# A change to a kernel

A Trainium2 kernel in raw Bass. Each change is traced through the code before it is run; then its result is given, and at the end why.

## The inputs

From the reference program:

~~~python
kernel_name = 'mk_xattn_ffn_d2_seqx_r4_55fe3f'
~~~

The reference program's inputs, by name, type and shape:

~~~text
x: float32 [4, 1024, 256]
ctx_1024: float32 [4, 64, 256]
mask_Bx1xSxS2_ik0: int32 [4, 1, 1024, 64]
L0_xattn_Wq: float32 [256, 256]
L0_xattn_bq: float32 [256]
L0_xattn_Wk: float32 [256, 256]
L0_xattn_bk: float32 [256]
L0_xattn_Wv: float32 [256, 256]
L0_xattn_bv: float32 [256]
L0_xattn_Wo: float32 [256, 256]
L0_xattn_bo: float32 [256]
L0_ffn_q_w: float32 [256, 256]
L0_ffn_k_w: float32 [256, 256]
L0_ffn_v_w: float32 [256, 256]
L0_ffn_out_w: float32 [256, 256]
L0_ffn_gate_w: float32 [256, 256]
L0_ffn_gate_b: float32 [256]
L0_ffn_scale_w: float32 [16, 16]
L0_ffn_n1_g: float32 [256]
L0_ffn_n1_b: float32 [256]
L0_ffn_n2_g: float32 [256]
L0_ffn_n2_b: float32 [256]
L0_ffn_moe_gate_w: float32 [256, 8]
L0_ffn_moe_gate_b: float32 [8]
L0_ffn_w1: float32 [8, 256, 512]
L0_ffn_b1: float32 [8, 512]
L0_ffn_ln_g: float32 [8, 512]
L0_ffn_ln_b: float32 [8, 512]
L0_ffn_w2: float32 [8, 512, 256]
L0_ffn_b2: float32 [8, 256]
L0_ffn_res_scale: float32 [8]
L1_xattn_Wq: float32 [256, 256]
L1_xattn_bq: float32 [256]
L1_xattn_Wk: float32 [256, 256]
L1_xattn_bk: float32 [256]
L1_xattn_Wv: float32 [256, 256]
L1_xattn_bv: float32 [256]
L1_xattn_Wo: float32 [256, 256]
L1_xattn_bo: float32 [256]
L1_ffn_Wg: float32 [8, 256]
L1_ffn_W1: float32 [8, 512, 256]
L1_ffn_W2: float32 [8, 256, 512]
L1_ffn_W3: float32 [8, 512, 256]
~~~

## The kernel

This version passes the check below. Parts that the changes do not touch are left out, as marked.

~~~python
import concourse.bass as bass
from concourse import mybir
from contextlib import ExitStack
fp32 = mybir.dt.float32
bf16 = mybir.dt.bfloat16
i32 = mybir.dt.int32
u32 = mybir.dt.uint32
ALU = mybir.AluOpType
ACT = mybir.ActivationFunctionType
X = mybir.AxisListType.X
ds = bass.ds
P = 128
B, S, D = 4, 1024, 256
# ... lines 14 to 17 left out
TOKENS = B * S
TILES = TOKENS // P
CT = 4
CW = CT * P
CHUNKS = TOKENS // CW
# ... lines 23 to 36 left out
            def _(pool):
                first = 0
                for i, number in enumerate(self.numbers):
                    if i + 1 == len(self.numbers) or self.numbers[i + 1] != number + 1:
                        pool.sem_clear(range(self.numbers[first], number + 1))
                        first = i + 1
    def sb(self, name, shape, dt=fp32):
        return self.ctx.enter_context(self.nc.sbuf_tensor(self.prefix + name, shape, dt))
    def ps(self, name, shape):
        return self.ctx.enter_context(self.nc.psum_tensor(self.prefix + name, shape, fp32))
    def sem(self, name):
        semaphore = self.ctx.enter_context(self.nc.semaphore(self.prefix + name))
        self.numbers.append(semaphore.num)
        return semaphore
def bc(ap, axis, shape):
    return ap.unsqueeze(axis).broadcast_to(shape)
# ... lines 53 to 59 left out
        self.w, self.loaded, self.issued = w, kit.sem("loaded"), False
# ... lines 61 to 73 left out
def cross_attention(nc, x_sb, ident, eps_pow, headmask, context, mask, name):
    masked, rest_loaded = mask is not None, context.x_rest_loaded
    wts, ctxT, bqk, bv, bo = context.wts, context.ctxT, context.bqk, context.bv, context.bo
    with ExitStack() as ctx:
        kit = Kit(nc, ctx, name + "_")
        sb, ps, sem = kit.sb, kit.ps, kit.sem
# ... lines 80 to 89 left out
        stats, mv = sb("stats", [P, CT, 6]), sb("mv", [P, CT, 2])
        var, rstd = sb("var", [P, CT]), sb("rstd", [P, CT])
# ... lines 92 to 106 left out
        stats_done, ln_stats, var_done, rstd_ready = sem("stats_done"), sem("ln_stats"), sem("var_done"), sem("rstd_ready")
# ... lines 108 to 125 left out
        with nc.Block() as block:
            @block.sync
            def _(sp):
                if not context.issued:
                    context.issue(sp)
                if masked:
                    sp.dma_start(mask_i[:], mask.rearrange("(t p) k -> p t k", p=P)).then_inc(mask_loaded, 16)
            @block.vector
            def _(dve):
# ... lines 135 to 200 left out
                def add_residual(c):
                    dve.wait_ge(bo_added, c + 1)
                    for bank in range(2):
                        dve.wait_ge(y_psum, 2 * c + bank + 1)
                        xs = x_sb[:, ds(CT * c + 2 * bank, 2), :]
# ... lines 206 to 226 left out
            def _(pool):
# ... lines 228 to 234 left out
                def norm_chunk(c, more):
# ... lines 236 to 240 left out
                    xs = x_sb[:, ds(CT * c, CT), :]
# ... lines 242 to 262 left out
            def _(act):
# ... lines 264 to 268 left out
                def evacuate_qT(c, half):
                    act.wait_ge(q_psum, 2 * c + half + 1)
                    nc.scalar.activation(qT[:, half, ds(CW * c, CW)], q_banks[half], ACT.Identity,
                                         bias=bqk[:, 0, half:half + 1]).then_inc(qT_ready, 1)
# ... lines 273 to 307 left out
                for half in range(HALVES):
                    act.wait_ge(k_psum, half + 1)
                    nc.scalar.activation(kT[:, half], front[:, half, 0:B * SC], ACT.Identity,
                                         bias=bqk[:, 1, half:half + 1]).then_inc(k_made, 1)
# ... lines 312 to 320 left out
            def _(pe):
# ... lines 322 to 395 left out
                pe.wait_ge(context.loaded, context.count)
# ... lines 397 to 410 left out
                pe.wait_ge(qT_ready, 2 * CHUNKS)
# ... lines 412 to 421 left out
KROWS = len(PAIRS) * DK
MROWS = 2
GH = 4
GROUPS = B * H // GH
KT = S // P
VW = DK + 1
UNITS = GROUPS * 2
def self_projections(nc, x_sb, src_sb, ident, eps_pow, w, q_parts, k_parts, v_dram):
    with ExitStack() as ctx:
        kit = Kit(nc, ctx, "sp_")
        sb, ps, sem = kit.sb, kit.ps, kit.sem
# ... lines 433 to 436 left out
        stats, mv = sb("stats", [P, CT, 6]), sb("mv", [P, CT, 2])
        var, rstd = sb("var", [P, CT]), sb("rstd", [P, CT])
# ... lines 439 to 446 left out
        loaded, blk_made = sem("loaded"), sem("blk_made")
        stats_done, ln_stats, var_done, rstd_ready = sem("stats_done"), sem("ln_stats"), sem("var_done"), sem("rstd_ready")
# ... lines 449 to 468 left out
        with nc.Block() as block:
            @block.sync
            def _(sp):
                sp.dma_start(wts[:], w["ffn_qkv"].rearrange("f (k p) n -> p f k n", p=P)).then_inc(loaded, 16)
                sp.dma_start(swcol[:], w["scale_w"]).then_inc(loaded, 16)
                q_runs = ((0, 3, 0, False), (3, 2, 0, False), (5, 1, 0, False))
                k_runs = ((0, 3, 0, True), (3, 2, 1, True), (5, 1, 2, True))
                def store(i, par):
# ... lines 477 to 480 left out
                    for parts, dram, ready, stored, runs in ((kpart, k_parts, k3, k_stored, k_runs),
                                                             (qpart, q_parts, q3, q_stored, q_runs)):
# ... lines 483 to 495 left out
            def _(dve):
                dve.wait_ge(loaded, 32)
                for half in range(HALVES):
                    nc.vector.tensor_tensor(swblk[:, half].rearrange("p (h d) -> p h d", d=DK),
                                            bc(w["headmask"][:], 2, [P, HH, DK]),
                                            bc(swcol[:, half:half + 1].broadcast_to([P, HH]), 2, [P, HH, DK]),
                                            ALU.mult).then_inc(blk_made, 1)
                for i in range(2):
                    nc.vector.memset(vt[i][:, :, :, :, DK:], 1.0).then_inc(blk_made, 1)
                def layernorm(c):
                    for t in range(CT):
                        nc.vector.bn_stats(stats[:, t], x_sb[:, ds(CT * c + t, 1), :]).then_inc(stats_done, 1)
                    if later(c, 1):
                        dve.wait_ge(var_done, c)
                        dve.wait_ge(xn_ready, CT * c)
                    passed(dve, stats_done, CT * (c + 1), turnstile)
                    for t in range(CT):
                        nc.vector.bn_aggr(mv[:, t], stats[:, t]).then_inc(ln_stats, 1)
                def ln_apply(c):
                    dve.wait_ge(rstd_ready, c + 1)
# ... lines 516 to 520 left out
                    for t in range(CT):
                        nc.vector.tensor_scalar(xn[:, t], x_sb[:, ds(CT * c + t, 1), :], mv[:, t, 0:1], rstd[:, t:t + 1],
                                                ALU.subtract, ALU.mult).then_inc(xn_ready, 1)
                def chunk(i, par, last):
# ... lines 525 to 527 left out
                    if not isinstance(i, int) or c + 2 < CHUNKS:
# ... lines 529 to 532 left out
                    nc.vector.tensor_tensor(krest[:], kps[:], kpart[par][:, 0], ALU.subtract).then_inc(krest_made, 1)
                    dve.wait_ge(th_ready, c + 1)
                    dve.wait_ge(qT_ready, c + 1)
                    nc.vector.scalar_tensor_tensor(out=qT[:], in0=th[:], scalar=1.0, in1=qT[:], op0=ALU.add,
                                                   op1=ALU.mult).then_inc(q_scaled, 1)
# ... lines 538 to 540 left out
                    nc.vector.tensor_tensor(qrest[:], qT[:], qpart[par][:, 0], ALU.subtract).then_inc(qrest_made, 1)
# ... lines 542 to 546 left out
            def _(pool):
                def make_rstd(c):
                    pool.wait_ge(ln_stats, CT * (c + 1))
                    nc.gpsimd.tensor_tensor(var[:], mv[:, :, 1], eps_pow[:, 0], ALU.add).then_inc(var_done, 1)
                    pool.wait_ge(var_done, c + 1)
                    if later(c, 1):
                        pool.wait_ge(xn_ready, CT * c)
                    nc.gpsimd.tensor_tensor(rstd[:], var[:], eps_pow[:, 1], ALU.pow).then_inc(rstd_ready, 1)
                def chunk(i, par, last):
                    c = 2 * i + par
                    pool.wait_ge(k2, c + 1)
                    nc.gpsimd.tensor_tensor(kpart[par][:, 2], krest[:], kpart[par][:, 1], ALU.subtract).then_inc(k3, 1)
                    if not isinstance(i, int) or c + 2 < CHUNKS:
                        make_rstd(c + 2)
                    pool.wait_ge(q2, c + 1)
                    nc.gpsimd.tensor_tensor(qpart[par][:, 2], qrest[:], qpart[par][:, 1], ALU.subtract).then_inc(q3, 1)
                make_rstd(0)
                make_rstd(1)
                batches(pool, chunk, True)
            @block.scalar
            def _(act):
# ... lines 568 to 575 left out
                def chunk(i, par, last):
# ... lines 577 to 604 left out
                    nc.scalar.activation(th[:], zps[:], ACT.Tanh, scale=0.5).then_inc(th_ready, 1)
# ... lines 606 to 615 left out
            def _(pe):
                def transpose_xn(c):
# ... lines 618 to 620 left out
                    for t in range(CT):
                        for half in range(HALVES):
                            last = nc.tensor.transpose(vps[:, half, t * P:(t + 1) * P],
                                                       xn[:, t, half * P:(half + 1) * P], ident[:])
# ... lines 625 to 652 left out
                    if later(c, 1):
                        pe.wait_ge(th_ready, c)
                    for half in range(HALVES):
                        last = nc.tensor.matmul(zps[:, half], swblk[:, half], qT[:, half], start=True, stop=True)
                    last.then_inc(z_psum, 1)
                pe.wait_ge(loaded, 32)
# ... lines 659 to 665 stand in the diff
        sb, ps, sem = kit.sb, kit.ps, kit.sem
        turnstile = sem("turnstile")
        qs = [sb(f"q{i}", [KROWS + MROWS, GH, S], bf16) for i in range(SETS)]
        ks = [sb(f"k{i}", [KROWS + MROWS, GH, S], bf16) for i in range(SETS)]
        vs = [sb(f"v{i}", [P, KT, GH, VW]) for i in range(SETS)]
        ex = [[sb(f"e{i}{p}", [P, 2, CW]) for p in range(2)] for i in range(2)]
        mpart = [sb(f"mpart{i}", [P, GH, CT, 2]) for i in range(2)]
        mfull = sb("mfull", [P, GH, CT])
# ... lines 674 to 679 stand in the diff
        misc = ps("misc", [P, CT, P])
        q_loaded, k_loaded, v_loaded = ([sem(f"{n}_loaded{i}") for i in range(SETS)] for n in "qkv")
        ones_made, b_scores, exp_done, pv_done = sem("ones_made"), sem("b_scores"), sem("exp_done"), sem("pv_done")
        a_scores, max_done, m_full, m_psum = sem("a_scores"), sem("max_done"), sem("m_full"), sem("m_psum")
        negm_hi, negm_ready, m_stored, m_loaded = sem("negm_hi"), sem("negm_ready"), sem("m_stored"), sem("m_loaded")
        o_evacuated, o_psum, rden_made, o_done = sem("o_evacuated"), sem("o_psum"), sem("rden_made"), sem("o_done")
        AM = GH * CT * 2
        def groups(eng, body):
            with eng.Fori(0, GROUPS // SETS - 1) as i:
                for j in range(SETS):
                    body(i * SETS + j, i, j)
            for g in range(GROUPS - SETS - 1, GROUPS):
                body(g, g // SETS, g % SETS)
        with nc.Block() as block:
            @block.sync
            def _(sp):
                def load(g, turn, s):
                    sp.dma_start(qs[s][0:KROWS], q_parts[ds(g, 1)].rearrange("g h r t -> r (g h) t")).then_inc(q_loaded[s], 16)
                    sp.dma_start(ks[s][0:KROWS], k_parts[ds(g, 1)].rearrange("g h r t -> r (g h) t")).then_inc(k_loaded[s], 16)
                    sp.dma_start(vs[s][:].rearrange("p k h v -> p k (h v)"),
                                 v_dram[ds(g, 1)].rearrange("g p k x -> p (g k) x")).then_inc(v_loaded[s], 16)
                def pass_max(a, s, qc):
                    sp.wait_ge(negm_ready, a + 1)
                    sp.dma_start(m_dram[ds(a, 1)].rearrange("a r c q -> (a c) r q"), negm[:]).then_inc(m_stored, 16)
                    sp.wait_ge(m_stored, 16 * (a + 1))
                    sp.dma_start(qs[s][KROWS:, :, qc * CW:(qc + 1) * CW],
                                 m_dram[ds(a, 1)].rearrange("a r (h t) q -> r (a h) (t q)", h=GH)).then_inc(m_loaded, 16)
                def body(g, turn, j):
                    for qc in range(2):
                        n = 2 * g + qc
                        if qc == 0 and not (isinstance(g, int) and g + 2 >= GROUPS):
                            sp.wait_ge(pv_done, 16 * n + 4)
                            load(g + 2, turn, (j + 2) % SETS)
                        a = n + 1
                        if not (isinstance(a, int) and a >= UNITS):
                            pass_max(a, (j + (a_is_next(qc))) % SETS, (qc + 1) % 2)
                def a_is_next(qc):
# ... lines 717 to 728 stand in the diff
                    head, rest = k // (CT * 2), k % (CT * 2)
                    dve.wait_ge(a_scores, AM * a + k + 1)
                    nc.vector.tensor_reduce(mpart[par][:, head, rest // 2, rest % 2:rest % 2 + 1], aps[k % 2][:], axis=X,
                                            op=ALU.max).then_inc(max_done, 1)
                def combine(a, par):
                    dve.wait_ge(max_done, AM * (a + 1))
# ... lines 735 to 737 left out
                def split_max(a):
# ... lines 739 to 741 left out
                    nc.vector.tensor_scalar(negm[:, 0], src, -1.0, None, ALU.mult).then_inc(negm_hi, 1)
                    dve.wait_ge(negm_hi, a + 1)
                    nc.vector.scalar_tensor_tensor(out=negm[:, 1], in0=src, scalar=-1.0, in1=negm[:, 0], op0=ALU.mult,
                                                   op1=ALU.subtract).then_inc(negm_ready, 1)
                def normalize(n):
# ... lines 747 to 750 left out
                    nc.vector.tensor_tensor(attn[:, ds(n, 1)].rearrange("p o (t h d) -> p (o t) h d", t=CT, h=GH),
                                            view[:, :, :, 0:DK], bc(rden[:], 3, [P, CT, GH, DK]),
                                            ALU.mult).then_inc(o_done, 1)
# ... lines 754 to 767 left out
                nc.vector.memset(o_sb[:], 1.0).then_inc(ones_made, 1)
                nc.vector.memset(ops[:], 0.0).then_inc(ones_made, 1)
# ... lines 770 to 782 left out
            def _(act):
                def body(g, turn, j):
                    for qc in range(2):
                        n = 2 * g + qc
                        for kt in range(KT):
                            for p in range(2):
                                act.wait_ge(b_scores, 16 * n + 2 * kt + p + 1)
                                act.wait_ge(pv_done, 16 * n + 2 * kt + p + 1)
                                nc.scalar.activation(ex[kt % 2][p][:], bps[p][:], ACT.Exp, scale=SCALE).then_inc(exp_done, 1)
                        act.wait_ge(pv_done, 16 * (n + 1) + 4)
                        act.wait_ge(o_psum, n + 1)
                        nc.scalar.activation(o_sb[:], ops[:], ACT.Copy).then_inc(o_evacuated, 1)
                act.wait_ge(ones_made, SETS + 2)
                groups(act, body)
            @block.tensor
            def _(pe):
# ... lines 799 to 809 left out
                def transpose_max(a):
# ... lines 811 to 813 left out
                    nc.tensor.transpose(misc[:].rearrange("p a b -> p (a b)")[0:GH * CT, 0:P],
                                        mfull[:].rearrange("p h t -> p (h t)"), ident[:]).then_inc(m_psum, 1)
                def transpose_out(n):
# ... lines 817 to 821 left out
                    for t in range(CT):
                        last = nc.tensor.transpose(misc[:, t], o_sb[:, t * P:(t + 1) * P], ident[:])
# ... lines 824 to 841 left out
                def body(g, turn, j):
                    known = isinstance(g, int)
                    s1 = (j + 1) % SETS
                    turn1 = turn + (j + 1) // SETS
# ... lines 846 to 866 left out
                pe.wait_ge(ones_made, SETS + 2)
# ... lines 868 to 878 left out
def attention_out(nc, src_sb, attn, ident, eps_pow, w, logits, top, topi, gathered_in, load_vectors):
    with ExitStack() as ctx:
        kit = Kit(nc, ctx, "ao_")
        sb, ps, sem = kit.sb, kit.ps, kit.sem
# ... lines 883 to 891 left out
        stats, mv = sb("stats", [P, CT, 6]), sb("mv", [P, CT, 2])
        var, rstd = sb("var", [P, CT]), sb("rstd", [P, CT])
# ... lines 894 to 896 left out
        loaded, cleared, zero_made, gbh_made = sem("loaded"), sem("cleared"), sem("zero_made"), sem("gbh_made")
# ... lines 898 to 900 left out
        stats_done, ln_stats, var_done, rstd_ready = sem("stats_done"), sem("ln_stats"), sem("var_done"), sem("rstd_ready")
# ... lines 902 to 909 left out
        with nc.Block() as block:
            @block.sync
            def _(sp):
                for dst, name in ((wg, "gate_w"), (wo, "out_w"), (wr, "moe_gate_w")):
                    sp.dma_start(dst[:], w[name].rearrange("(k p) n -> p k n", p=P)).then_inc(loaded, 16)
                for dst, name in ((br, "moe_gate_b"), (n1g, "n1_g"), (n1b, "n1_b")):
                    sp.dma_start(dst[:], w[name].partition_broadcast(P)).then_inc(loaded, 16)
                sp.dma_start(gb[:], w["gate_b"]).then_inc(loaded, 16)
                load_vectors(sp)
                sp.wait_ge(zero_made, 1)
                sp.dma_start(gathered_in.rearrange("(k p) d -> p k d", p=P),
                             bc(zero[:], 1, [P, MT, D])).then_inc(cleared, 16)
                sp.wait_ge(cleared, 16)
            @block.gpsimd
            def _(pool):
                def body(c, more):
                    pool.wait_ge(ln_stats, CT * (c + 1))
                    nc.gpsimd.tensor_tensor(var[:], mv[:, :, 1], eps_pow[:, 0], ALU.add).then_inc(var_done, 1)
                    pool.wait_ge(var_done, c + 1)
                    if later(c, 1):
                        pool.wait_ge(yn_ready, CT * c)
                    nc.gpsimd.tensor_tensor(rstd[:], var[:], eps_pow[:, 1], ALU.pow).then_inc(rstd_ready, 1)
                    pool.wait_ge(yn_ready, CT * (c + 1))
                    nc.gpsimd.tensor_tensor(xr[:], xr[:], bc(n1g[:], 1, [P, CT, D]), ALU.mult).then_inc(yg_ready, 1)
                    pool.wait_ge(yg_ready, c + 1)
                    nc.gpsimd.tensor_tensor(xr[:], xr[:], bc(n1b[:], 1, [P, CT, D]), ALU.add).then_inc(xr_ready, 1)
                pool.wait_ge(loaded, 16 * 7)
                chunks(pool, body)
            @block.scalar
            def _(act):
# ... lines 940 to 950 left out
                def gate(c):
                    act.wait_ge(gate_psum, c + 1)
                    for half in range(HALVES):
                        nc.scalar.activation(th[:, half], gps[:, half], ACT.Tanh, bias=gbh[:, half:half + 1],
                                             scale=0.5).then_inc(th_ready, 1)
# ... lines 956 to 983 left out
            def _(dve):
                nc.vector.memset(zero[:], 0.0).then_inc(zero_made, 1)
                dve.wait_ge(loaded, 16 * 7)
                nc.vector.tensor_scalar(gbh[:], gb[:], 0.5, None, ALU.mult).then_inc(gbh_made, 1)
                def apply_gate(c):
# ... lines 989 to 992 left out
                    nc.vector.scalar_tensor_tensor(out=ogT[:], in0=th[:], scalar=1.0, in1=outT[:], op0=ALU.add,
                                                   op1=ALU.mult).then_inc(og_ready, 1)
                def add_router_bias(c):
                    dve.wait_ge(lg_psum, c + 1)
                    nc.vector.tensor_tensor(logits[:, ds(CT * c, CT), :],
                                            xps[:, 0, 0:CT * E8].rearrange("p (t e) -> p t e", t=CT),
                                            bc(br[:], 1, [P, CT, E8]), ALU.add).then_inc(lg_ready, 1)
                def body(c, more):
                    for bank in range(2):
                        dve.wait_ge(y_psum, 2 * c + bank + 1)
                        nc.vector.scalar_tensor_tensor(
                            out=y[:, 2 * bank:2 * bank + 2], in0=yps[:, bank].rearrange("p (t d) -> p t d", t=2), scalar=0.5,
                            in1=src_sb[:, ds(CT * c + 2 * bank, 2), :], op0=ALU.mult, op1=ALU.add).then_inc(y_ready, 1)
# ... lines 1006 to 1010 left out
                    for t in range(CT):
                        nc.vector.bn_aggr(mv[:, t], stats[:, t]).then_inc(ln_stats, 1)
# ... lines 1013 to 1099 left out
                one=kit.sb("one", [P, TILES]), tri=tri, ones=ones)
# ... lines 1101 to 1104 left out
def route_tokens(nc, w, src_sb, logits, top, topi, tri, ones, wsum, slot_i, tile_expert, gathered_in,
                 load_weights):
    with ExitStack() as ctx:
        kit = Kit(nc, ctx, "rt_")
        sb, sem = kit.sb, kit.sem
# ... lines 1110 to 1123 left out
        with nc.Block() as block:
            @block.sync
            def _(sp):
                load_weights(sp)
            @block.gpsimd
            def _(pool):
                nc.gpsimd.iota(iota8[:], [[1, E8]], base=0, channel_multiplier=0,
                               allow_small_or_imprecise_dtypes=True).then_inc(iota_made, 1)
                pool.wait_ge(iota_made, 1)
                nc.gpsimd.iota(iotam[:], [[1, MT]], base=0, channel_multiplier=0,
                               allow_small_or_imprecise_dtypes=True).then_inc(iota_made, 1)
                pool.wait_ge(slots_ready, 1)
                for t in range(TILES):
                    pool.indirect_dma_start(out=gathered_in, out_offset=bass.IndirectOffsetOnAxis(ap=slot_i[:, t:t + 1], axis=0),
                                            in_=src_sb[:, t, :], in_offset=None).then_inc(scattered, 16)
                pool.wait_ge(scattered, 16 * TILES)
            @block.scalar
            def _(act):
                act.wait_ge(delta_ready, 1)
                nc.scalar.activation(delta[:], delta[:], ACT.Exp).then_inc(exp_ready, 1)
            @block.tensor
            def _(pe):
                pe.wait_ge(marks_ready, 1)
                prefix_products(nc, pe, pf, markb, products)
            @block.vector
            def _(dve):
# ... lines 1150 to 1154 left out
                nc.vector.tensor_tensor(delta[:], top[:, :, 1], top[:, :, 0], ALU.subtract).then_inc(delta_ready, 1)
# ... lines 1156 to 1172 left out
                link(nc.vector.tensor_tensor_scan(end[:], pf["one"][:, 0:E8], tiles[:], 0.0, ALU.mult, ALU.add))
# ... lines 1174 to 1187 left out
def expert_tiles(nc, ident, eps_pow, w, ew, spent, tile_expert, gathered_in, gathered_out):
    U, AHEAD = 4, 3
    with ExitStack() as ctx:
        kit = Kit(nc, ctx, "ex_")
        sb, ps, sem = kit.sb, kit.ps, kit.sem
# ... lines 1193 to 1197 left out
        stats, mv = sb("stats", [P, 2, 6]), sb("mv", [P, 2, 2])
        var, rstd = sb("var", [P, 2]), sb("rstd", [P, 2])
# ... lines 1200 to 1208 left out
        var_done, rstd_ready, hn_ready = sem("var_done"), sem("rstd_ready"), sem("hn_ready")
        hT_psum, hT_ready, y_psum, xb_ready, y_ready = (sem("hT_psum"), sem("hT_ready"), sem("y_psum"), sem("xb_ready"),
                                                        sem("y_ready"))
        def turns(eng, body):
            for j in range(U):
                body(j, 0, j, True)
            with eng.Fori(1, MT // U - 1) as i:
# ... lines 1216 to 1221 left out
        with nc.Block() as block:
            @block.sync
            def _(sp):
                def load(k, j):
                    sp.dma_start(xg[j][:], gathered_in[ds(P * k, P), :]).then_inc(x_loaded[j], 16)
                def body(k, turn, j, ahead):
                    if ahead:
                        if later(k, 1):
                            passed(sp, xb_ready, k + 2, turnstile)
                            passed(sp, xT_psum, k, turnstile)
                        load(k + AHEAD, (j + AHEAD) % U)
                for k in range(AHEAD):
                    load(k, k)
                turns(sp, body)
                for i in range(U):
                    sp.wait_ge(y_stored[i], 16 * (MT // U))
            @block.tensor
            def _(pe):
                def transpose_x(k, turn, j):
# ... lines 1241 to 1243 left out
                    for half in range(HALVES):
                        last = nc.tensor.transpose(xps[j % 2][:, half * P:(half + 1) * P], xg[j][:, half * P:(half + 1) * P],
                                                   ident[:])
# ... lines 1247 to 1256 left out
                def body(k, turn, j, ahead):
# ... lines 1258 to 1262 left out
                    for f in range(FK):
                        last = nc.tensor.transpose(tps[j % 2][:, f * P:(f + 1) * P], hb[j][:, f * P:(f + 1) * P], ident[:])
# ... lines 1265 to 1280 left out
            def _(act):
# ... lines 1282 to 1287 left out
                def gelu(k, j):
# ... lines 1289 to 1292 left out
                    for f in range(FK):
                        last = nc.scalar.activation(hT[j % 2][:, f], tps[j % 2][:, f * P:(f + 1) * P], ACT.Gelu,
                                                    bias=ew["bt"][:, f, ds(e, 1)], scale=ew["g"][:, f, ds(e, 1)])
# ... lines 1296 to 1312 left out
            def _(dve):
                def add_b1(k, j, e):
# ... lines 1315 to 1320 left out
                    nc.vector.bn_aggr(mv[:, j % 2], stats[:, j % 2]).then_inc(ln_stats, 1)
                def apply_norm(k, j):
                    dve.wait_ge(rstd_ready, k + 1)
                    nc.vector.tensor_scalar(hb[j][:], hb[j][:], mv[:, j % 2, 0:1], rstd[:, j % 2:j % 2 + 1], ALU.subtract,
                                            ALU.mult).then_inc(hn_ready, 1)
                def finish(k, j):
                    e = expert(dve, k)
                    dve.wait_ge(y_psum, k + 1)
                    dve.wait_ge(xb_ready, k + 3)
                    nc.vector.scalar_tensor_tensor(out=xb[j][:], in0=yps[j % 2][:, 0:D], scalar=ew["rs"][:, ds(e, 1)],
                                                   in1=xb[j][:], op0=ALU.mult, op1=ALU.add).then_inc(y_ready, 1)
                def body(k, turn, j, ahead):
                    if ahead:
                        add_b1(k + AHEAD, (j + AHEAD) % U, expert(dve, k + AHEAD))
                    if later(k, 1):
                        finish(k - 1, (j - 1) % U)
# ... lines 1337 to 1339 left out
                nc.vector.tensor_tensor(ew["b2"][:], ew["b2"][:], bc(ew["rs"][:], 2, [P, E8, D]), ALU.mult).then_inc(ew["b2_scaled"], 1)
                dve.wait_ge(ew["b2_scaled"], 1)
                nc.vector.memset(var[:], 0.0).then_inc(xb_ready, 2)
                nc.vector.memset(rstd[:], 0.0).then_inc(y_ready, 2)
# ... lines 1344 to 1347 left out
                finish(MT - 1, (MT - 1) % U)
            @block.gpsimd
            def _(pool):
                def make_rstd(k, j):
                    par = slice(j % 2, j % 2 + 1)
                    pool.wait_ge(ln_stats, k + 1)
                    nc.gpsimd.tensor_tensor(var[:, par], mv[:, j % 2, 1:2], eps_pow[:, 0, 0:1], ALU.add).then_inc(var_done, 1)
                    pool.wait_ge(var_done, k + 1)
                    nc.gpsimd.tensor_tensor(rstd[:, par], var[:, par], eps_pow[:, 1, 0:1], ALU.pow).then_inc(rstd_ready, 1)
# ... lines 1357 to 1370 left out
                pool.wait_ge(xb_ready, 2)
                add_b2(0, 0, 0)
                for k in range(AHEAD):
                    make_rstd(k, k)
                turns(pool, body)
def combine_experts(nc, x_sb, src_sb, eps_pow, w, wsum, slot_i, gathered_out):
# ... lines 1377 to 1396 stand in the diff
                    for t in range(CT * c, CT * (c + 1)):
                        pool.indirect_dma_start(out=yg[:, t, :], out_offset=None, in_=gathered_out,
                                                in_offset=bass.IndirectOffsetOnAxis(ap=slot_i[:, t:t + 1], axis=0)
# ... lines 1400 to 1415 stand in the diff
                    dve.wait_ge(gathered[c], 16 * CT)
                    if c >= 2:
                        dve.wait_ge(x_done, c - 1)
                    for t in range(CT):
                        nc.vector.scalar_tensor_tensor(out=z[c % 2][:, t], in0=yg[:, CT * c + t],
                                                       scalar=wsum[:, CT * c + t:CT * c + t + 1], in1=src_sb[:, CT * c + t],
                                                       op0=ALU.mult, op1=ALU.add).then_inc(z_ready, 1)
                    for t in range(CT):
                        dve.wait_ge(z_ready, CT * c + t + 1)
                        nc.vector.bn_stats(stats[:, t], z[c % 2][:, t]).then_inc(stats_done, 1)
# ... lines 1426 to 1447 stand in the diff
                trif=sb("trif", [P, P]), tri=sb("tri", [P, P], bf16), ones=sb("ones", [P, P], bf16))
def make_constants(nc, kit, k, load):
    made = kit.sem("constants_made")
    with nc.Block() as block:
        @block.sync
        def _(sp):
            load(sp)
        @block.gpsimd
        def _(pool):
# ... lines 1457 to 1463 left out
            link(nc.gpsimd.memset(k["ident"][:], 0.0))
            link(nc.gpsimd.affine_select(out=k["ident"][:], in_=k["ident"][:], compare_op=ALU.not_equal, fill=1.0, base=0,
# ... lines 1466 to 1476 left out
def load_inputs(sp, kit, x_sb, x, context):
    first_loaded, rest_loaded = kit.sem("x_first_loaded"), kit.sem("x_rest_loaded")
    tiles = x.rearrange("(t p) d -> p t d", p=P)
    sp.dma_start(x_sb[:, 0:CT], tiles[:, 0:CT]).then_inc(first_loaded, 16)
# ... lines 1481 to 1483 left out
    sp.dma_start(x_sb[:, CT:], tiles[:, CT:]).then_inc(rest_loaded, 16)
# ... lines 1485 to 1487 left out
def self_attention_moe(nc, kit, x_sb, k, w):
    q_parts = nc.dram_tensor("q_parts", (GROUPS, GH, KROWS, S), bf16, kind="Internal").ap()
    k_parts = nc.dram_tensor("k_parts", (GROUPS, GH, KROWS, S), bf16, kind="Internal").ap()
    v_dram = nc.dram_tensor("v_groups", (GROUPS, P, KT, GH * VW), fp32, kind="Internal").ap()
    m_dram = nc.dram_tensor("neg_maxima", (UNITS, MROWS, GH * CT, P), bf16, kind="Internal").ap()
    gathered_in = nc.dram_tensor("expert_in", (MT * P, D), fp32, kind="Internal").ap()
    gathered_out = nc.dram_tensor("expert_out", (MT * P, D), fp32, kind="Internal").ap()
    ident, eps_pow = k["ident"], k["eps_pow"]
    w = dict(w, headmask=k["headmask"])
    with ExitStack() as ctx:
        own = Kit(nc, ctx, "sm_")
        src_sb = own.sb("src", [P, TILES, D])
        self_projections(nc, x_sb, src_sb, ident, eps_pow, w, q_parts, k_parts, v_dram)
# ... lines 1501 to 1507 left out
            for dst, source in loads:
                sp.dma_start(dst, source).then_inc(semaphore, 16)
            return 16 * len(loads)
        def load_vectors(sp):
            ew["b_count"] = issue(sp, [(ew["b1"][:].rearrange("p e f -> p (e f)"), w["b1"].partition_broadcast(P)),
                                      (ew["b2"][:].rearrange("p e f -> p (e f)"), w["b2"].partition_broadcast(P)),
# ... lines 1514 to 1520 stand in the diff
            ek = Kit(nc, ctx2, "ew_")
            ew.update(w1=ek.sb("w1", [P, HALVES, E8, F1]), w2=ek.sb("w2", [P, FK, E8, D]), w_loaded=ek.sem("w_loaded"))
            def load_weights(sp):
                loads = [(ew["w1"][:, half], w["w1"][:, half * P:(half + 1) * P, :].rearrange("e p f -> p e f"))
                         for half in range(HALVES)]
                loads += [(ew["w2"][:, f], w["w2"][:, f * P:(f + 1) * P, :].rearrange("e p d -> p e d")) for f in range(FK)]
# ... lines 1527 to 1529 left out
            expert_tiles(nc, ident, eps_pow, w, ew, (logits, top), tile_expert, gathered_in, gathered_out)
        combine_experts(nc, x_sb, src_sb, eps_pow, w, wsum, slot_i, gathered_out)
# ... lines 1532 to 1534 left out
def token_scores(nc, x_sb, ident, eps_pow, w, sc, xn_dram, out):
    with ExitStack() as ctx:
        kit = Kit(nc, ctx, "ts_")
        sb, ps, sem = kit.sb, kit.ps, kit.sem
        turnstile = sem("turnstile")
        wg = sb("wg", [P, HALVES, E8])
        stats, mv = sb("stats", [P, CT, 6]), sb("mv", [P, CT, 2])
        var, rstd = sb("var", [P, CT]), sb("rstd", [P, CT])
# ... lines 1543 to 1546 left out
        loaded, x_stored = sem("loaded"), sem("x_stored")
        xn_stored = [sem(f"xn_stored{i}") for i in range(2)]
        stats_done, ln_stats, var_done, rstd_ready = sem("stats_done"), sem("ln_stats"), sem("var_done"), sem("rstd_ready")
        xn_ready, xnT_psum, xnT_ready, s_psum, s_ready = (sem("xn_ready"), sem("xnT_psum"), sem("xnT_ready"), sem("s_psum"),
                                                          sem("s_ready"))
        def turns(eng, body):
            with eng.Fori(0, CHUNKS // 2) as i:
                for par in range(2):
                    body(i, par, 2 * i + par)
        with nc.Block() as block:
            @block.sync
            def _(sp):
                sp.dma_start(wg[:], w["Wg"].rearrange("(k p) e -> p k e", p=P)).then_inc(loaded, 16)
                sp.dma_start(out.rearrange("(t p) d -> p t d", p=P), x_sb[:]).then_inc(x_stored, 16)
                xv = xn_dram.rearrange("(t p) d -> p t d", p=P)
                def body(i, par, c):
                    sp.wait_ge(xn_ready, CT * (c + 1))
                    sp.dma_start(xv[:, ds(CT * c, CT), :], xn[par][:]).then_inc(xn_stored[par], 16)
                turns(sp, body)
                sp.wait_ge(x_stored, 16)
                for par in range(2):
                    sp.wait_ge(xn_stored[par], 16 * (CHUNKS // 2))
            @block.vector
            def _(dve):
                def moments(c):
                    for t in range(CT):
                        nc.vector.bn_stats(stats[:, t], x_sb[:, ds(CT * c + t, 1), :]).then_inc(stats_done, 1)
                    passed(dve, stats_done, CT * (c + 1), turnstile)
                    for t in range(CT):
                        nc.vector.bn_aggr(mv[:, t], stats[:, t]).then_inc(ln_stats, 1)
                def body(i, par, c):
                    moments(c)
                    dve.wait_ge(rstd_ready, c + 1)
                    dve.wait_ge(ln_stats, CT * (c + 1))
                    dve.wait_ge(xn_stored[par], 16 * i)
                    dve.wait_ge(xnT_psum, c)
                    for t in range(CT):
                        nc.vector.tensor_scalar(xn[par][:, t], x_sb[:, ds(CT * c + t, 1), :], mv[:, t, 0:1], rstd[:, t:t + 1],
                                                ALU.subtract, ALU.mult).then_inc(xn_ready, 1)
                turns(dve, body)
            @block.gpsimd
            def _(pool):
                def body(i, par, c):
                    pool.wait_ge(ln_stats, CT * (c + 1))
                    nc.gpsimd.tensor_tensor(var[:], mv[:, :, 1], eps_pow[:, 0], ALU.add).then_inc(var_done, 1)
                    pool.wait_ge(var_done, c + 1)
                    nc.gpsimd.tensor_tensor(rstd[:], var[:], eps_pow[:, 1], ALU.pow).then_inc(rstd_ready, 1)
                turns(pool, body)
            @block.scalar
            def _(act):
                def body(i, par, c):
                    act.wait_ge(xnT_psum, c + 1)
                    nc.scalar.activation(xnT[par][:], tps[par][:], ACT.Copy).then_inc(xnT_ready, 1)
                    act.wait_ge(s_psum, c + 1)
                    nc.scalar.activation(sc[:, ds(CT * c, CT), :], sps[par][:, 0:CT * E8].rearrange("p (t e) -> p t e", t=CT),
                                         ACT.Copy).then_inc(s_ready, 1)
                turns(act, body)
            @block.tensor
            def _(pe):
                def body(i, par, c):
                    pe.wait_ge(xn_ready, CT * (c + 1))
                    for t in range(CT):
                        for half in range(HALVES):
                            last = nc.tensor.transpose(tps[par][:, half, t * P:(t + 1) * P],
                                                       xn[par][:, t, half * P:(half + 1) * P], ident[:])
                    last.then_inc(xnT_psum, 1)
                    pe.wait_ge(xnT_ready, c + 1)
                    pe.wait_ge(s_ready, c)
                    for t in range(CT):
                        for k in range(HALVES):
                            last = nc.tensor.matmul(sps[par][:, t * E8:(t + 1) * E8], xnT[par][:, k, t * P:(t + 1) * P],
                                                    wg[:, k], start=(k == 0), stop=(k == HALVES - 1))
                    last.then_inc(s_psum, 1)
                pe.wait_ge(loaded, 16)
                turns(pe, body)
def choose_tokens(nc, k, sc, idx, wt):
    STEPS, TRIED = 15, 3
    with ExitStack() as ctx:
        kit = Kit(nc, ctx, "ct_")
        sb, sem = kit.sb, kit.sem
# ... lines 1627 to 1635 left out
        digits, shift, tries = (sb(n, [P, STEPS, TRIED], i32) for n in ("digits", "shift", "tries"))
# ... lines 1637 to 1663 left out
        per_expert = lambda b: bc(b[:], 1, [P, TILES, E8])
# ... lines 1665 to 1675 left out
        with nc.Block() as block:
            @block.gpsimd
            def _(pool):
# ... lines 1679 to 1684 left out
                link(nc.gpsimd.iota(shift[:], [[-2, STEPS], [0, TRIED]], base=2 * (STEPS - 1), channel_multiplier=0))
# ... lines 1686 to 1697 left out
            def _(act):
                act.wait_ge(centered, 1)
                nc.scalar.activation(ex[:], ex[:], ACT.Exp).then_inc(exp_ready, 1)
# ... lines 1701 to 1734 left out
            def _(dve):
# ... lines 1736 to 1765 left out
                def next_digit(i):
# ... lines 1767 to 1774 left out
                    nc.vector.tensor_tensor(ge[:], bc(sc[:], 1, [P, TRIED, TILES, E8]),
                                            bc(try_thr[:].bitcast(fp32), 2, [P, TRIED, TILES, E8]), ALU.is_ge).then_inc(ge_ready, 1)
# ... lines 1777 to 1854 left out
        sb, ps, sem = kit.sb, kit.ps, kit.sem
# ... lines 1856 to 1882 left out
            def _(sp):
                def load(e, par):
                    for dst, name in ((w1, "W1"), (w3, "W3"), (w2, "W2")):
                        sp.dma_start(dst[par][:], w[name][ds(e, 1)].rearrange("e (k p) n -> p (e k) n", p=P)).then_inc(w_loaded[par], 16)
                def body(e, turn, par, last):
                    if not last:
                        sp.wait_ge(y_psum, 2 * e)
                        load(e + 1, (par + 1) % 2)
                load(0, 0)
                experts(sp, body)
# ... lines 1893 to 1948 left out
            def _(act):
                def evacuate_xT(e):
                    act.wait_ge(xT_psum, e + 1)
                    act.wait_ge(h_psum, 2 * FK * e)
                    nc.scalar.activation(xT[:], tps[:], ACT.Copy).then_inc(xT_ready, 1)
                def body(e, turn, par, last):
                    for f in range(FK):
                        act.wait_ge(h_psum, 2 * (FK * e + f) + 1)
                        act.wait_ge(h_ready, FK * e + f + 1)
                        nc.scalar.activation(act1[f % 2][:], p1[f % 2][:], ACT.Silu).then_inc(silu_ready, 1)
                    if not last:
                        evacuate_xT(e + 1)
                evacuate_xT(0)
                experts(act, body)
            @block.vector
            def _(dve):
                def body(e, turn, par, last):
                    dve.wait_ge(y_psum, 2 * e)
                    for f in range(FK):
                        dve.wait_ge(silu_ready, FK * e + f + 1)
                        dve.wait_ge(h_psum, 2 * (FK * e + f) + 2)
                        nc.vector.tensor_tensor(hT[:, f], p3[f % 2][:], act1[f % 2][:], ALU.mult).then_inc(h_ready, 1)
                    for a in range(CAPT):
                        dve.wait_ge(y_psum, 2 * e + a // 2 + 1)
                        nc.vector.tensor_scalar(yo[par][:, a], yps[:, a // 2, (a % 2) * D:(a % 2 + 1) * D],
                                                wt[:, ds(e, 1), a], None, ALU.mult).then_inc(y_ready, 1)
                nc.vector.memset(yo[0][:], 0.0).then_inc(h_ready, 2)
                experts(dve, body)
# ... lines 1977 to 1985 left out
def decoder(nc, a, out):
    with ExitStack() as ctx:
        kit = Kit(nc, ctx, "x_")
        x_sb = kit.sb("x", [P, TILES, D])
# ... lines 1990 to 2039 left out
~~~

## The check

Each version is built for the chip and then run in the instruction-level simulator with its race detector on. The run must end, and the outputs must be finite and agree with the reference within bounds. A version can fail by a data race, a semaphore race, a deadlock, NaN or inf, wrong values, a read of memory that it has not written, or a refusal by the build. The simulator fills memory that was never written with NaN and refuses most reads of bytes that still belong to an earlier tile.

## Change 1, to the kernel above

~~~diff
--- before.py
+++ after.py
@@ -659,7 +659,7 @@
                 pe.wait_ge(blk_made, 4)
                 transpose_xn(0)
                 batches(pe, chunk, True)
-def self_attention(nc, attn, ident, q_parts, k_parts, v_dram, m_dram):
+def self_attention(nc, attn, ident, q_parts, k_parts, v_dram, m_dram, x_sb, n2_b):
     SETS = 3
     with ExitStack() as ctx:
         kit = Kit(nc, ctx, "sa_")
@@ -674,6 +674,8 @@
         negm = sb("negm", [GH * CT, MROWS, P], bf16)
         o_sb = sb("o", [P, CW])
         rden = sb("rden", [P, CT, GH])
+        n2b = sb("n2b", [P, D])
+        n2b_loaded, x_biased = sem("n2b_loaded"), sem("x_biased")
         bps = [ps(f"b{p}", [P, 2, CW]) for p in range(2)]
         aps = [ps(f"a{i}", [P, CW]) for i in range(2)]
         ops = ps("ops", [P, CW])
@@ -717,12 +719,19 @@
                     return 1 if qc == 1 else 0
                 load(0, 0, 0)
                 load(1, 0, 1)
+                sp.dma_start(n2b[:], n2_b.partition_broadcast(P)).then_inc(n2b_loaded, 16)
                 pass_max(0, 0, 0)
                 groups(sp, body)
             @block.gpsimd
             def _(pool):
                 for s in range(SETS):
                     nc.gpsimd.memset(ks[s][KROWS:], 1.0).then_inc(ones_made, 1)
+                pool.wait_ge(ones_made, SETS + 2)
+                pool.wait_ge(n2b_loaded, 16)
+                with pool.Fori(0, CHUNKS) as c:
+                    xs = x_sb[:, ds(CT * c, CT), :]
+                    nc.gpsimd.tensor_tensor(xs, xs, bc(n2b[:], 1, [P, CT, D]), ALU.add).then_inc(x_biased, 1)
+                    pool.wait_ge(x_biased, c + 1)
             @block.vector
             def _(dve):
                 def maxima(a, k, par):
@@ -1377,20 +1386,20 @@
     with ExitStack() as ctx:
         kit = Kit(nc, ctx, "co_")
         sb, sem = kit.sb, kit.sem
-        n2g, n2b = sb("n2g", [P, D]), sb("n2b", [P, D])
+        n2g = sb("n2g", [P, D])
         yg = sb("yg", [P, TILES, D])
         z = [sb(f"z{i}", [P, CT, D]) for i in range(2)]
         stats, mv = sb("stats", [P, CT, 6]), sb("mv", [P, CT, 2])
-        var, rstd = sb("var", [P, CT]), sb("rstd", [P, CT])
+        var, rstd, shift = sb("var", [P, CT]), sb("rstd", [P, CT]), sb("shift", [P, CT])
         loaded, z_ready, stats_done, ln_stats = sem("loaded"), sem("z_ready"), sem("stats_done"), sem("ln_stats")
         gathered = [sem(f"gathered{c}") for c in range(CHUNKS)]
-        var_done, rstd_ready, zn_ready, zg_ready, x_biased, x_done = (sem("var_done"), sem("rstd_ready"), sem("zn_ready"),
-                                                                      sem("zg_ready"), sem("x_biased"), sem("x_done"))
+        var_done, rstd_ready, zn_ready, zg_ready, x_done = (sem("var_done"), sem("rstd_ready"), sem("zn_ready"),
+                                                                      sem("zg_ready"), sem("x_done"))
+        shift_ready = sem("shift_ready")
         with nc.Block() as block:
             @block.sync
             def _(sp):
                 sp.dma_start(n2g[:], w["n2_g"].partition_broadcast(P)).then_inc(loaded, 16)
-                sp.dma_start(n2b[:], w["n2_b"].partition_broadcast(P)).then_inc(loaded, 16)
             @block.gpsimd
             def _(pool):
                 def gather(c):
@@ -1400,16 +1409,24 @@
                                                 ).then_inc(gathered[c], 16)
                 gather(0)
                 gather(1)
-                pool.wait_ge(loaded, 32)
                 for c in range(CHUNKS):
                     pool.wait_ge(ln_stats, CT * (c + 1))
                     nc.gpsimd.tensor_tensor(var[:], mv[:, :, 1], eps_pow[:, 0], ALU.add).then_inc(var_done, 1)
                     pool.wait_ge(var_done, c + 1)
+                    if c >= 1:
+                        pool.wait_ge(zn_ready, CT * c)
                     nc.gpsimd.tensor_tensor(rstd[:], var[:], eps_pow[:, 1], ALU.pow).then_inc(rstd_ready, 1)
                     if c + 2 < CHUNKS:
                         gather(c + 2)
-                    pool.wait_ge(zn_ready, CT * (c + 1))
-                    nc.gpsimd.tensor_tensor(z[c % 2][:], z[c % 2][:], bc(n2g[:], 1, [P, CT, D]), ALU.mult).then_inc(zg_ready, 1)
+            @block.scalar
+            def _(act):
+                for c in range(CHUNKS):
+                    act.wait_ge(shift_ready, c + 1)
+                    act.wait_ge(rstd_ready, c + 1)
+                    act.wait_ge(z_ready, CT * (c + 1))
+                    for t in range(CT):
+                        nc.scalar.activation(z[c % 2][:, t], z[c % 2][:, t], ACT.Identity, bias=shift[:, t:t + 1],
+                                             scale=rstd[:, t:t + 1]).then_inc(zn_ready, 1)
             @block.vector
             def _(dve):
                 def moments(c):
@@ -1426,22 +1443,25 @@
                     for t in range(CT):
                         dve.wait_ge(stats_done, CT * c + t + 1)
                         nc.vector.bn_aggr(mv[:, t], stats[:, t]).then_inc(ln_stats, 1)
-                dve.wait_ge(loaded, 32)
+                def finish(c):
+                    xs = x_sb[:, CT * c:CT * (c + 1), :]
+                    dve.wait_ge(zn_ready, CT * (c + 1))
+                    nc.vector.tensor_tensor(z[c % 2][:], z[c % 2][:], bc(n2g[:], 1, [P, CT, D]), ALU.mult).then_inc(zg_ready, 1)
+                    dve.wait_ge(zg_ready, c + 1)
+                    nc.vector.tensor_tensor(xs, xs, z[c % 2][:], ALU.add).then_inc(x_done, 1)
+                dve.wait_ge(loaded, 16)
                 moments(0)
                 for c in range(CHUNKS):
-                    xs = x_sb[:, CT * c:CT * (c + 1), :]
-                    nc.vector.tensor_tensor(xs, xs, bc(n2b[:], 1, [P, CT, D]), ALU.add).then_inc(x_biased, 1)
                     dve.wait_ge(rstd_ready, c + 1)
                     dve.wait_ge(ln_stats, CT * (c + 1))
-                    for t in range(CT):
-                        nc.vector.tensor_scalar(z[c % 2][:, t], z[c % 2][:, t], mv[:, t, 0:1], rstd[:, t:t + 1], ALU.subtract,
-                                                ALU.mult).then_inc(zn_ready, 1)
+                    if c >= 1:
+                        dve.wait_ge(zn_ready, CT * c)
+                    nc.vector.scalar_tensor_tensor(out=shift[:], in0=mv[:, :, 0], scalar=-1.0, in1=rstd[:], op0=ALU.mult,
+                                                   op1=ALU.mult).then_inc(shift_ready, 1)
                     if c + 1 < CHUNKS:
-                        dve.wait_ge(zn_ready, CT * (c + 1))
+                        dve.wait_ge(shift_ready, c + 1)
                         moments(c + 1)
-                    dve.wait_ge(zg_ready, c + 1)
-                    dve.wait_ge(x_biased, c + 1)
-                    nc.vector.tensor_tensor(xs, xs, z[c % 2][:], ALU.add).then_inc(x_done, 1)
+                    finish(c)
 def allocate_constants(kit):
     sb = kit.sb
     return dict(ident=sb("ident", [P, P]), eps_pow=sb("eps_pow", [P, 2, CT]), headmask=sb("headmask", [P, HH]),
@@ -1514,7 +1534,7 @@
                                       (ew["g"][:], w["ln_g"]), (ew["bt"][:], w["ln_b"]), (ew["rs"][:], w["res_scale"].partition_broadcast(P))], ew["b_loaded"])
         with ExitStack() as ctx2:
             attn = Kit(nc, ctx2, "at_").sb("attn", [P, UNITS + 1, CT * GH * DK])
-            self_attention(nc, attn, ident, q_parts, k_parts, v_dram, m_dram)
+            self_attention(nc, attn, ident, q_parts, k_parts, v_dram, m_dram, x_sb, w["n2_b"])
             attention_out(nc, src_sb, attn, ident, eps_pow, w, logits, top, topi, gathered_in,
                           load_vectors)
         with ExitStack() as ctx2:
~~~

### Trace

1. The diff, hunk by hunk.
   - `self_attention` gains parameters `x_sb` and `n2_b`.
   - It allocates `n2b` [P, D] fp32 (1024 B per partition) and semaphores `n2b_loaded` and `x_biased`.
   - sync loads `n2b` before `pass_max(0, 0, 0)`. gpsimd adds `n2b` to `x_sb` in a `Fori(0, CHUNKS)`.
   - `combine_experts` drops its own `n2b`, its load and `x_biased`; it adds `shift` [P, CT] and `shift_ready`.
   - Its pool loses the `n2g` multiply and gains `zn_ready >= CT * c` before the pow. A scalar block does the normalisation on `z`.
   - Its vector block computes `shift`, multiplies by `n2g` and adds into `x_sb` in `finish`. The call site passes `x_sb, w["n2_b"]`.

2. Who else touches `x_sb` while attention runs? `self_projections` reads it (`bn_stats`, `tensor_scalar`) in its own Block, which ends before. The printed sync, vector, scalar and tensor lines of `self_attention` use qs, ks, vs, ex, misc and attn. `attention_out`, `route_tokens` and `expert_tiles` receive no `x_sb`; their residual is `src_sb`, a separate tensor `own.sb("src", ...)`. The next printed user is `combine_experts`. The early bias reaches no reader that wanted the unbiased value.

3. The pool stream in attention. The three memsets give `ones_made` 3, and the vector memsets of `o_sb` and `ops` give the other 2, so `SETS + 2` = 5 is reached; those memsets wait on nothing from the pool. `n2b_loaded` reaches 16 from a single DMA with its own semaphore, so the full count means the data landed. The DMA sits before `pass_max`, ahead of any wait of the sync engine. CHUNKS = 4096/512 = 8. Trip 0 touches tiles 0..3 and waits for 1; trip 3 touches 12..15 and waits for 4; trip 7 touches 28..31 and waits for 8. Slices are disjoint and each partition stays within its own core, so the Q7 warning about other cores' partitions is not met. Both operands are SBUF fp32, legal on this engine.

4. Is there room for 1 KiB more? The runs of 3, 2 and 1 pairs give six pairs; with `KROWS + MROWS` at most 128 and a head width that is a power of two, DK is at most 16. Taking DK = 16, H = 16 gives UNITS = 32. Per partition: x 32768, src 32768, attn 33*256*4 = 33792, qs and ks 6*8192 = 49152, vs 3*2176 = 6528, ex 4*4096 = 16384, the small ones 2688, n2b 1024. The sum is 175104 B, 171 KiB, against about 208 KiB usable by the Trainium skill's SBUF page. The expert vectors, router tensors and constants come on top; the allocation lines of the first two are left out, but about 37 KiB is free for them. In `combine_experts` the footprint falls.

5. `combine_experts`, first trip. `moments(0)` waits `gathered[0]` 64, writes z[0] (`z_ready` 4), runs bn_stats and then bn_aggr (`ln_stats` 4). Pool: `ln_stats` 4 passes, var, `var_done` 1, rstd, `rstd_ready` 1, gather(2). Vector: `rstd_ready` 1, shift, `shift_ready` 1, then `moments(1)` writes z[1], mv and stats. Scalar: `shift_ready` 1, `rstd_ready` 1, `z_ready` 4, four activations, `zn_ready` 4. `finish(0)`: `zn_ready` 4, multiply, `zg_ready` 1, add, `x_done` 1.

6. Does scalar overwrite z[0] while bn_stats still reads it? Each bn_aggr waits for `stats_done` of its tile, pool waits `ln_stats` 4, and scalar waits `rstd_ready` 1. The chain closes the in-place write.

7. Does `moments(1)` overwrite mv under a reader? Readers are pool's var add and the vector's shift. The first precedes `rstd_ready` 1, since pool waits `var_done` before the pow; the second is covered by `dve.wait_ge(shift_ready, c + 1)`. The old wait on `zn_ready` could go because scalar does not read mv.

8. The single-buffered `shift` and `rstd`. At c = 1 scalar might still use the values of chunk 0. The shift write waits `zn_ready` 4, and the pow waits `zn_ready` 4. Vector's own read of the old rstd comes before `shift_ready` 1, which scalar required before producing `zn_ready`. At c = 4 both wait for 16, at c = 7 for 28, equal to completion of chunk c-1. Var at c+1 is written after `ln_stats` 4(c+2), which follows vector's `rstd_ready` c+1 and so the old pow.

9. z reuse. `moments(2)`, called at c = 1, waits `x_done` 1, after `finish(0)` in program order. `moments(7)`, at c = 6, waits 6; `finish(5)` has supplied it. The slot z[1] is then past scalar's activations, the multiply and the add of chunk 5.

10. Can the four engines form a cycle? Middle trip c = 4: pool needs `ln_stats` 20 from `moments(4)`, run at vector trip 3, and `zn_ready` 16 from scalar chunk 3, which needs only `shift_ready` 4 and `rstd_ready` 4. Vector's `finish(3)` needs `zn_ready` 16 as well. Then `rstd_ready` 5 arrives and vector proceeds. `gather(c + 2)` is issued after rstd c, so `gathered[5]` comes at pool trip 3 and `moments(5)` at vector trip 4 finds it. At the last trip c = 7 no moments and no gather run; `finish(7)` waits 32, which scalar reaches. No dependency points forward.

11. Semaphore ownership: `zn_ready` is raised by scalar only, `zg_ready`, `x_done` and `shift_ready` by vector only, `rstd_ready` by pool only. `loaded` receives one DMA and the remaining wait is 16; pool no longer reads `n2g`, so its removed wait guards nothing.

12. Arithmetic and operands. shift = (mean * -1) * rstd, with in0 `mv[:, :, 0]` and in1 `rstd[:]` both [P, 4]. The Trainium skill's ScalarE page gives `func(scale * in + bias)` with [128,1] pointers for both, so the result is z*rstd - mean*rstd, the old formula up to rounding. Then n2g is applied, and x + n2b + z keeps the old order of additions. Rounding may shift later token scores by a few ulp; a swap at a selection boundary is the only numeric doubt.

13. Weighing: no fault was found. The riskiest new access is the scalar in-place write of `z[c % 2]` using single-buffered `shift` and `rstd`, closed by `dve.wait_ge(zn_ready, CT * c)` and `pool.wait_ge(zn_ready, CT * c)` on reuse and by `act.wait_ge(rstd_ready, c + 1)` on entry. The early update of `x_sb` has no competing reader. The forecast is a pass, with small residual risk in left-out space terms and in selection rounding.

Verdict before the run: it passes the check (chance of passing: 88 in 100).

### Result

The version passed the check.

## Why change 1 passed

A near version failed with a data race:

~~~text
RaceCondition: Serialization hazard (Pool instruction with Q7 core 0 writing SBUF partitions 96-111 then Pool instruction with Q7 core 6 writing SBUF partitions 96-111): the earlier instruction is Pool instruction #116 and engine Pool is only synchronized with Pool instructions through #113 when the current instruction issues; two Q7 cores both reading, or both writing, the same 16 SBUF partitions at the same time can corrupt data and hang the Pool engine (seen on trn2 hardware). Make the Pool engine wait for the earlier instruction's completion before it issues the current one.
Earlier instruction:
[cut]
~~~

From that version to this one:

~~~diff
--- before.py
+++ after.py
@@ -727,8 +727,10 @@
                 for s in range(SETS):
                     nc.gpsimd.memset(ks[s][KROWS:], 1.0).then_inc(ones_made, 1)
+                pool.wait_ge(ones_made, SETS + 2)
                 pool.wait_ge(n2b_loaded, 16)
                 with pool.Fori(0, CHUNKS) as c:
                     xs = x_sb[:, ds(CT * c, CT), :]
                     nc.gpsimd.tensor_tensor(xs, xs, bc(n2b[:], 1, [P, CT, D]), ALU.add).then_inc(x_biased, 1)
+                    pool.wait_ge(x_biased, c + 1)
             @block.vector
             def _(dve):
~~~

The easiest break is the hand-over on the Pool queue from `nc.gpsimd.memset(ks[s][KROWS:], 1.0)` to the new add on `x_sb`. The deciding rule comes from the message, with the settled core counting: Q7 cores are counted from an operand's start partition, and two cores must not both write the same 16 partitions at once. The memset starts at KROWS, 96 by the message's range (six pairs of DK = 16), so core 0 writes there. The add starts at partition 0, so core 6 writes 96-111. The bytes differ (`ks` against `x_sb`), but the partitions coincide.

`pool.wait_ge(ones_made, SETS + 2)` closes this. The target 5 is the whole supply, three Pool memsets and two vector memsets, so it cannot pass before every memset has completed. The near version lacked it, and `n2b_loaded` says nothing about a memset. Its message names core 0 then core 6 on 96-111, with Pool synchronized only through #113 while #116 is the earlier instruction, likely the last memset. The other added line, `pool.wait_ge(x_biased, c + 1)`, orders one add behind the previous. Those adds have the same start partition and disjoint slices, and the message does not show that this wait is needed (that wait alone removed: not run).

On a chip. No chip run of this version is shown, and a pass in the simulator leaves that open.

The trace in hindsight. The forecast was right, but the hazard that mattered was dismissed for a wrong reason in step 3. "each partition stays within its own core" is false: partitions 96-111 belong to core 0 in the memsets and to core 6 in the add. Step 3 counted `ones_made` to 5 only as reachable, not as the guard.
Step 4: "the small ones 2688" is false. 256 + 64 + 512 + 2048 + 64 gives 2944, so the sum is 175360 B, not 175104; the margin stays. It also rested on inferred DK and left-out allocations.
Step 13 named the scalar write of `z[c % 2]` as riskiest; steps 5 to 10 recount correctly, except that step 10's "needs only" leaves out scalar's third wait, `act.wait_ge(z_ready, CT * (c + 1))`, 16 for chunk 3; `moments(3)` supplies it at vector trip 2, so no cycle arises.
The result settles the doubts over space and selection rounding for this check.

To carry over. When a Pool compute instruction is added behind another one with a different start partition, work out which Q7 core covers each 16-partition block in both, even for different tensors.
